# A change to a kernel

A Trainium2 kernel in raw Bass. Each change is traced through the code before it is run; then its result is given, and at the end why.

## The inputs

From the reference program:

~~~python
kernel_name = 'mk_adaln_d2_jaxref_r8_89d2e4'
~~~

The reference program's inputs, by name, type and shape:

~~~text
L0_attn_inputs: float32 [1, 2048, 128]
L0_attn_WQ: float32 [128, 128]
L0_attn_WK: float32 [128, 128]
L0_attn_WV: float32 [128, 128]
L0_ffn_Wr: float32 [128, 16]
L0_ffn_br: float32 [16]
L0_ffn_W1: float32 [16, 128, 512]
L0_ffn_b1: float32 [16, 512]
L0_ffn_W2: float32 [16, 512, 128]
L0_ffn_b2: float32 [16, 128]
L0_c: float32 [1, 128]
L0_wmod: float32 [128, 768]
L1_attn_W_qkvb: float32 [3088, 128]
L1_attn_W_o: float32 [128, 1024]
L1_attn_ln_g: float32 [128]
L1_attn_ln_b: float32 [128]
L1_ffn_gate_w: float32 [128, 16]
L1_ffn_gate_b: float32 [16]
L1_ffn_w1: float32 [16, 128, 176]
L1_ffn_b1: float32 [16, 176]
L1_ffn_w3: float32 [16, 128, 176]
L1_ffn_b3: float32 [16, 176]
L1_ffn_w2: float32 [16, 176, 128]
L1_ffn_b2: float32 [16, 128]
L1_ffn_sw1: float32 [128, 352]
L1_ffn_sb1: float32 [352]
L1_ffn_sw3: float32 [128, 352]
L1_ffn_sb3: float32 [352]
L1_ffn_sw2: float32 [352, 128]
L1_ffn_sb2: float32 [128]
L1_c: float32 [1, 128]
L1_wmod: float32 [128, 768]
~~~

## The kernel

This version passes the check below. Parts that the changes do not touch are left out, as marked.

~~~python
import functools
from contextlib import ExitStack
import concourse.bass as bass
from concourse import mybir
ALU = mybir.AluOpType
ACT = mybir.ActivationFunctionType
AX_X = mybir.AxisListType.X
F32 = mybir.dt.float32
BF16 = mybir.dt.bfloat16
I32 = mybir.dt.int32
U32 = mybir.dt.uint32
P = 128
# ... lines 13 to 17 left out
def settle(eng, passed):
    eng.sem_inc(passed, 1)
# ... lines 20 to 34 left out
def run_unrolled(n, ring, work, steps=None):
# ... lines 36 to 54 left out
def run_slots(eng, n, ring, work, look_up=None):
# ... lines 56 to 66 left out
def build(nc, x, WQ, WK, WV, Wr0, br0, W1, b1, W2, b2, c01, wmod0, wmod1,
          WqkvbT, WoT, ln_g, ln_b, Wr1, br1, w1, b1e, w3, b3e, w2, b2e,
          sw1, sb1, sw3, sb3, sw2, sb2, out):
    T, D = x.shape
    NT = T // P
# ... lines 72 to 83 left out
    PADT = T + 2 * BAND
    TOPK = 2
    NX = 16
    SLOTS = TOPK * T // P + E - 1
    REGION = T + P
# ... lines 89 to 92 left out
    assert D == P and T % (2 * P) == 0 and SLOTS <= P
    xs = [nc.dram_tensor(f"sorted_tokens_{l}", [ROWS, RW], F32, kind="Internal").ap() for l in range(2)]
    ys = [nc.dram_tensor(f"results_{l}", [TOPK * T, D], F32, kind="Internal").ap() for l in range(2)]
    with ExitStack() as ctx:
# ... lines 97 to 119 left out
        rows0 = late[:, 0:NT * TOPK * RW].rearrange("p (t k w) -> p t k w", t=NT, k=TOPK)
# ... lines 121 to 128 left out
        before = sb("before", [P, P], BF16)
        ones = sb("ones", [P, P], BF16)
        zeros = sb("zeros", [P, RW])
        result_row = sb("result_row", [P, NT, TOPK], I32)
# ... lines 133 to 136 left out
        real_tiles = sb("real_tiles", [1, 1], I32)
# ... lines 138 to 141 left out
        gates = sb("gates", [P, NT, TOPK])
# ... lines 143 to 148 left out
        rows_all = sb("rows", [P, NR * TOPK * RW])
        rows = rows_all[:, :].rearrange("p (b k w) -> p b k w", b=NR, k=TOPK)
# ... lines 151 to 188 left out
        xg = [work[:, RW * b:RW * b + RW] for b in range(NX)]
        yo = [work[:, 4736 + D * b:4736 + D * b + D] for b in range(NX)]
# ... lines 191 to 201 left out
        passed = sem("passed")
# ... lines 203 to 222 left out
        def ln_stats(dve, n, src, t, b):
            settle(dve, passed)
            dve.bn_stats(n["stats"][:, b % 2, :], src).then_inc(n["moments"], 1)
        def ln_moments(dve, n, t, b):
            dve.wait_ge(n["moments"], 2 * t + 1)
            settle(dve, passed)
# ... lines 229 to 252 left out
        def router(layer, ln, scale_shift, logits_ps, rank_ps, xT_ps):
            n = f"router{layer}_"
            kept = NT // 2 if layer else 2
            return {
# ... lines 257 to 269 left out
                "at": sb(n + "at", [P, NT // 2, 4], I32),
# ... lines 271 to 307 left out
        def pick_parts(dve, r):
            def add_bias(t, h, g, k):
                dve.wait_ge(r["logits"], t + 1)
                c = g if r["layer"] else h
                dve.tensor_tensor(r["lg"][:, c, :, :], r["logits_ps"],
                                  brB[:, r["layer"], :].unsqueeze(1).to_broadcast([P, 2, E]),
                                  ALU.add).then_inc(r["picked"], 1)
            def largest(t, h, g, k):
                dve.wait_ge(r["picked"], k + 1)
                settle(dve, passed)
# ... lines 318 to 320 left out
            def indices(t, h, g, k):
# ... lines 322 to 324 left out
                settle(dve, passed)
# ... lines 326 to 334 left out
            def one_hot(t, h, g, k):
                dve.wait_ge(r["picked"], k + 5)
                dve.tensor_tensor(r["hot"][:, h, :, :, :],
                                  expert_id[:, :].unsqueeze(1).unsqueeze(1).to_broadcast([P, 2, TOPK, E]),
                                  r["ti"][:, h, :, 0:TOPK].unsqueeze(3).to_broadcast([P, 2, TOPK, E]),
                                  ALU.is_equal).then_inc(r["picked"], 1)
            def both(t, h, g, k):
                dve.wait_ge(r["picked"], k + PICK[r["layer"]] - 1)
                after(dve, r["rank"], g - 1)
                dve.tensor_tensor(r["pick"][:, h, :, :], r["hot"][:, h, :, 0, :], r["hot"][:, h, :, 1, :],
                                  ALU.add).then_inc(r["picked"], 1)
# ... lines 346 to 373 left out
        def place_parts(dve, r):
            def by_expert(t, h, g, k):
                dve.wait_ge(r["rank"], g + 1)
                dve.tensor_tensor(r["rk"][:, h, :, :], r["rank_ps"],
                                  region_at[:, :].unsqueeze(1).to_broadcast([P, 2, E]),
                                  ALU.add).then_inc(r["placed"], 1)
                dve.tensor_tensor(macc[:, r["layer"], :, :], macc[:, r["layer"], :, :], r["pick"][:, h, :, :],
                                  ALU.add).then_inc(r["placed"], 1)
# ... lines 382 to 392 left out
            def summed(t, h, g, k):
                dve.wait_ge(r["placed"], k + 3)
                dve.reduce_max(r["at"][:, g, :],
# ... lines 396 to 408 left out
        def pool_double(pool, r, t, b):
            pool.wait_ge(r["ln"]["normed"], t + 1)
            settle(pool, passed)
            a = t % NR
            pool.tensor_copy(rows[:, a, 1, 0:D], rows[:, a, 0, 0:D]).then_inc(r["doubled"], 1)
            pool.tensor_copy(rows[:, a, :, D:D + 1].rearrange("p k a -> p (k a)").bitcast(I32),
                             result_row[:, bass.ds(t, 1), :].rearrange("p a k -> p (a k)")).then_inc(r["doubled"], 1)
# ... lines 416 to 421 left out
        router0 = router(0, ln2, (mcol[:, 0, 2:3], mcol[:, 0, 3:4]), *small,
# ... lines 423 to 430 left out
        routers = [router0, router1]
# ... lines 432 to 444 left out
        t_real = sem("t_real_slots")
        d_free = sem("d_work_free")
        z_sent = sem("zero_rows_sent")
        e_x = [sem(f"e_x{b}") for b in range(NX)]
        e_y = [sem(f"e_y{b}") for b in range(NX)]
        e_yb = sem("e_biased_result")
        e_xT, e_xTc, e_h, e_hb, e_hT, e_hTc, e_o, e_yo = (
            sem("e_xT"), sem("e_xTc"), sem("e_hidden"), sem("e_hb"), sem("e_hT"), sem("e_hTc"),
            sem("e_out"), sem("e_yo"))
# ... lines 454 to 468 left out
        def zero_rows(eng, engine, l, first, count):
            eng.wait_ge(t_counted, l + 1)
            for a in range(first, first + count, 8):
                n = table(engine, counts, 0, T)(a, 8)
                for i in range(8):
                    eng.dma_start(xs[l][bass.ds(n[i] + (a + i) * REGION, P), :], zeros[:, :]).then_inc(z_sent, 16)
        def table(engine, entries, at, top):
            def look_up(t, count):
                _, values = nc.values_load_multi_w_load_instructions(
                    entries[0:1, bass.ds(t + at, count)], engines=[engine], min_val=0, max_val=top,
                    skip_runtime_bounds_check_because="experts are made with a minimum against E - 1, rows and "
                                                      "counts come from the counts of at most T tokens")
                return values
            return look_up
        def uses(b):
            return len(range(b, SLOTS, NX))
        def hidden_half(b, c):
            return bank[:, 1 + 2 * (2 * c // C0) + b % 2, (c % (C0 // 2)) * P:(c % (C0 // 2) + 1) * P]
        def landed(l, t):
            return 32 * (t // NX) if l == 0 else 32 * uses(t % NX) + 16 * (t // NX)
        def moved(l, t):
            return 16 * (l * uses(t % NX) + t // NX)
        def all_row(ap, n):
            return ap.rearrange("(a n) -> a n", a=1).to_broadcast([P, n])
        def xt(t):
            return xres[:, bass.ds(t * D, D)]
        block = ctx.enter_context(nc.Block())
        @block.sync
        def _(sp):
# ... lines 498 to 526 left out
            for l in range(2):
                zero_rows(sp, mybir.EngineType.SP, l, 0, (E // 2, E)[l])
                sp.wait_ge(t_ready, l + 1)
                def rows_written():
                    sp.wait_ge(z_sent, 32 + 16 * E * (l + 1))
                    if l == 0:
                        for h in range(2):
                            sp.wait_ge(router0["sent"][h], SENT0)
# ... lines 535 to 537 left out
                def load(t, b, q, row):
                    if l or t >= NX:
                        after(sp, e_xT, l * SLOTS + t - NX + 1)
                        settle(sp, passed)
                        after(sp, e_y[b], moved(l, t))
                        settle(sp, passed)
                    sp.dma_start(xg[b], xs[l][bass.ds(row, P), :]).then_inc(e_x[b], 16)
                def load_expert(t):
# ... lines 546 to 548 left out
                    sp.dma_start(w1r[t % NW].rearrange("p (a h) -> p a h", a=1),
                                 W1[bass.ds(e, 1), :, :].rearrange("e d h -> d e h")).then_inc(e_x[t % NX], 16)
                place = table(mybir.EngineType.SP, tbl, 0, ROWS - P)
                if l == 0:
# ... lines 553 to 556 left out
                    for s in range(SLOTS + NW):
                        if s < SLOTS:
                            load(s, s % NX, s // NX, place(s, 1)[0])
# ... lines 560 to 564 left out
                else:
                    rows_written()
                    run_slots(sp, SLOTS, NX, [(0, None), (0, load)], place)
                def wait_real_results():
                    sp.wait_ge(t_real, l + 1)
                    n = sp.value_load(real_tiles[0:1, 0:1], min_val=NT * TOPK, max_val=SLOTS)
                    for b in range(NX):
                        sp.wait_ge(e_y[b], (n + (NX - 1 - b)) // NX * 16 + 16 * l * uses(b))
                        settle(sp, passed)
                def weights1(t, b, q):
                    e = bass.ds(t, 1)
# ... lines 576 to 585 left out
                def results(t, b, q):
                    if b % 2:
                        return
                    if not (isinstance(t, int) and t < 4):
                        sp.wait_ge(d_x, 2 * (t - 2))
                        settle(sp, passed)
                    to = yg_first[:, 2 * D * b:2 * D * (b + 2)] if t < 4 else big[:, ob + 2 * D * b:ob + 2 * D * (b + 2)]
                    sp.dma_start(to.rearrange("p (a e) -> p a e", a=2), pair_rows(0, t)).then_inc(d_g[b // 2], 16)
                def pair_rows(l, t):
                    return (ys[l].rearrange("(n k) d -> n (k d)", k=TOPK)[bass.ds(t * P, 2 * P), :]
                            .rearrange("(a p) e -> p a e", a=2))
                wait_real_results()
                if l == 0:
                    results(0, 0, 0)
                    results(2, 2, 0)
                    for b in range(NX):
                        sp.wait_ge(e_y[b], 16 * uses(b))
                    settle(sp, d_free)
                    sp.wait_ge(e_o, SLOTS)
                    sp.wait_ge(e_yo, SLOTS)
# ... lines 606 to 614 left out
                    for h in range(NT // 2):
                        sp.wait_ge(g_x, 2 * h + 2)
                        sp.dma_start(out[2 * h * P:2 * (h + 1) * P, :].rearrange("(a p) d -> p a d", a=2),
                                     xres[:, 2 * h * D:2 * (h + 1) * D].rearrange("p (a d) -> p a d", a=2)
                                     ).then_inc(g_st, 16)
            sp.wait_ge(g_st, 16 * (NT // 2))
            for b in range(NX):
                sp.wait_ge(e_y[b], 32 * uses(b))
        @block.gpsimd
        def _(pool):
            pool.memset(zeros[:, :], 0.0)
            pool.memset(eps[:, :], EPS)
            pool.memset(ones[:, :], 1.0)
            pool.memset(macc[:, :, :, :], 0.0)
            pool.memset(hT[:, 0:BAND], 0.0)
            pool.memset(hT[:, BAND + T:PADT], 0.0)
            pool.memset(kT[:, 0:BAND], 0.0)
            pool.memset(kT[:, BAND + T:PADT], 0.0)
            pool.memset(rows_all[:, :], 0.0)
            pool.memset(sm[:, :, WIN:WIN + 2], 0.0)
            pool.memset(pr[:, :, WIN + 1:2 * P], 0.0)
            pool.memset(work[:, 6020:6144], 0.0)
            pool.iota(result_row[:, :, :], [[TOPK * P, NT], [1, TOPK]], base=0, channel_multiplier=TOPK)
            pool.memset(ident[:, :], 0.0)
            pool.memset(band[:, :], 1.0)
            pool.memset(before[:, :], 1.0)
            pool.memset(upto[:, :], 1.0)
            pool.iota(expert_id[:, :], [[1, E]], base=0, channel_multiplier=0, allow_small_or_imprecise_dtypes=True)
            pool.iota(region_at[:, :], [[REGION, E]], base=0, channel_multiplier=0, allow_small_or_imprecise_dtypes=True)
            pool.iota(slot_id[:, :], [[0, 1]], base=0, channel_multiplier=1,
                      allow_small_or_imprecise_dtypes=True).then_inc(s_consts, 1)
            pool.wait_ge(s_consts, 1)
            pool.affine_select(out=ident[:, :], in_=ident[:, :], compare_op=ALU.not_equal, fill=1.0, base=0,
                               pattern=[[1, P]], channel_multiplier=-1)
            pool.affine_select(out=band[:, :], in_=band[:, :], compare_op=ALU.is_ge, fill=0.0, base=0,
                               pattern=[[1, WIN]], channel_multiplier=-1)
            pool.memset(zeros[:, D:D + 1].bitcast(I32), NOWHERE)
            pool.affine_select(out=before[:, :], in_=before[:, :], compare_op=ALU.is_ge, fill=0.0, base=-1,
                               pattern=[[1, P]], channel_multiplier=-1)
            pool.affine_select(out=upto[:, :], in_=upto[:, :], compare_op=ALU.is_ge, fill=0.0, base=0,
                               pattern=[[1, E]], channel_multiplier=-1).then_inc(s_consts, 1)
            pool.wait_ge(s_consts, 2)
            pool.affine_select(out=band[:, :], in_=band[:, :], compare_op=ALU.is_ge, fill=0.0, base=2 * BAND - 1,
                               pattern=[[-1, WIN]], channel_multiplier=1).then_inc(s_consts, 1)
            def ends_ready(half):
                pool.memset(ends_of[half][0:2 * BAND, :, D:D + 1], 1.0).then_inc(a_tail, 1)
            def tails(g):
                pool.wait_ge(a_v, g + 2)
                pool.tensor_copy(ends_of[g // 2][0:2 * BAND, 4 * (g % 2):4 * (g % 2) + 4, 0:D],
                                 V[0:2 * BAND, 4 * g + 1:4 * g + 5, 0:D]).then_inc(a_tail, 1)
            pool.memset(V[:, :, D:D + 1], 1.0).then_inc(a_tail, 1)
            pool.tensor_copy(rows0[:, :, :, D:D + 1].rearrange("p t k a -> p (t k a)").bitcast(I32),
                             result_row[:, :, :].rearrange("p t k -> p (t k)")).then_inc(a_tail, 1)
            ends_ready(0)
            tails(0)
            def send0(t, b, q):
                if b % 2 == 0:
                    return
                g = t // 2
                pool.wait_ge(ln2["normed"], t + 1)
                pool.wait_ge(router0["placed"], RANK * (g + 1))
                pool.wait_ge(router0["gated"], GATE * (g + 1))
                for i in range(2):
                    for k in range(TOPK):
                        c = 2 * i + k
                        pool.indirect_dma_start(xs[0], bass.IndirectOffsetOnAxis(router0["at"][:, g, c:c + 1], 0),
                                                rows0[:, t - 1 + i, k, :], None).then_inc(router0["sent"][b // 2], 16)
            tails(1)
            tails(2)
            ends_ready(1)
            send0(1, 1, 0)
            send0(3, 3, 0)
            tails(3)
            for t in range(5, NT, 2):
                send0(t, t % 4, t // 4)
            def scatter_results(l):
                def stage(t, b, q, e):
                    pool.wait_ge(e_yo, l * SLOTS + t + 1)
                    pool.indirect_dma_start(ys[l], bass.IndirectOffsetOnAxis(xg[b][:, D:D + 1].bitcast(I32), 0),
                                            yo[b], None,
# ... lines 695 to 700 stand in the diff
                    after(pool, d_x, 2 * t + k)
                    y = yg_first[:, 2 * D * b:2 * D * (b + 1)] if t < 4 else yg[b]
                    pool.tensor_tensor(xt(t), xt(t), y[:, k * D:(k + 1) * D], ALU.add).then_inc(d_x, 1)
            def product(t, b, q):
                pool.wait_ge(d_f, 2 * t + 2)
                f = ef[b % 2]
                pool.tensor_tensor(rf[b % 2][:, 0:HD], f[:, 0:HD], f[:, HD:2 * HD], ALU.mult).then_inc(d_qk, 1)
            def residual(t, b, q):
                pool.wait_ge(ln4["normed"], t + 1)
                pool.tensor_tensor(ya[b], ln4["xn"][b], lnG[:, 0, :], ALU.mult).then_inc(d_y, 1)
                pool.wait_ge(d_y, 3 * t + 1)
                pool.tensor_tensor(ya[b], ya[b], lnG[:, 1, :], ALU.add).then_inc(d_y, 1)
                pool.wait_ge(d_y, 3 * t + 2)
                pool.tensor_tensor(xt(t), xt(t), ya[b], ALU.add).then_inc(d_y, 1)
            def double1(t, b, q):
                pool_double(pool, router1, t, b)
            def send1(i):
                def stage(t, b, q):
                    if b % 2 == 0:
                        return
                    g = t // 2
                    pool.wait_ge(router1["placed"], RANK * (g + 1))
                    pool.wait_ge(router1["doubled"], 2 * (t + i) if i else 2 * t)
                    for k in range(TOPK):
                        c = 2 * i + k
                        pool.indirect_dma_start(xs[1], bass.IndirectOffsetOnAxis(router1["at"][:, g, c:c + 1], 0),
                                                rows[:, (t - 1 + i) % NR, k, :], None).then_inc(sent1(g), 16)
                return stage
            run_unrolled(NT, 4, [
                (5, residual), (0, add_results), (10, send1(0)), (6, double1), (3, product), (8, send1(1))])
            run_slots(pool, SLOTS, NX, [(0, scatter_results(1))])
        @block.scalar
        def _(act):
            act.dma_start(wmod[:, 0, :], wmod0).then_inc(ld_c, 16)
            act.preload_act_table_set("natural_log_exp_and_others")
            for k, w in ((1, WK), (2, WV)):
                act.dma_start(Wa[:, k, :], w).then_inc(ld_attn, 16)
            act.wait_ge(ld_silu, 16)
            act.activation(sc[:, 0, :], cT[:, :], ACT.Exp, scale=-1.0).then_inc(s_silu_act, 1)
            act.dma_start(wmod[:, 1, :], wmod1).then_inc(ld_c1, 16)
            act.dma_start(Wa[:, 0, :], WQ).then_inc(ld_attn, 16)
            act.wait_ge(s_consts, 3)
            def deviations(g):
                act.wait_ge(a_mv, 4 * (g + 1))
                act.activation(r1[:, 0, 4 * g:4 * g + 4], mv1[:, 4 * g:4 * g + 4, 1], ACT.Ln,
                               bias=eps[:, :]).then_inc(a_rstd, 1)
                act.wait_ge(a_rstd, 2 * g + 1)
                act.activation(r1[:, 1, 4 * g:4 * g + 4], r1[:, 0, 4 * g:4 * g + 4], ACT.Exp,
                               scale=-0.5).then_inc(a_rstd, 1)
            def hidden(g):
                act.wait_ge(a_xT, g + 1)
                act.activation(hT[:, 512 * g + BAND:512 * (g + 1) + BAND], bank[:, g % 2, :], ACT.Identity,
                               bias=mcol[:, 0, 0:1], scale=mcol[:, 0, 1:2]).then_inc(a_h, 1)
            def keys(g):
                act.wait_ge(a_kp, g + 1)
                act.copy(kT[:, 512 * g + BAND:512 * (g + 1) + BAND], bank[:, 2, :]).then_inc(a_k, 1)
            deviations(0)
            deviations(1)
            act.wait_ge(s_mod_ready, 2)
            hidden(0)
            deviations(2)
            hidden(1)
            deviations(3)
            keys(0)
            hidden(2)
            hidden(3)
            def beside(s):
                if s in (4, 5, 10):
                    keys({4: 1, 5: 2, 10: 3}[s])
            def queries(t, b, q):
                act.wait_ge(b_q, t + 1)
                after(act, b_s, t - 1)
                act.copy(qT[:, b % 2, :], bank[:, 0, 0:P]).then_inc(b_qT, 1)
            def exps(t, b, q):
                act.wait_ge(b_nm, t + 1)
                after(act, b_pT, t - 1)
                act.activation(pr[:, b % 2, 0:WIN + 1], sm[:, b % 2, 0:WIN + 1], ACT.Exp,
                               bias=st6[:, 2, b:b + 1]).then_inc(b_p, 1)
            def probs(t, b, q):
                act.wait_ge(b_pT, t + 1)
                after(act, b_o, t - 1)
                act.copy(pT[:, b % 2, :], bank[:, 3, 0:2 * P]).then_inc(b_pTc, 1)
            def modulate0(t, b, q):
                act_modulate(act, router0, t, b)
            def deviation2(t, b, q):
                ln_deviation(act, ln2, t, b)
            def exps0(t, b, q):
                act_exps(act, router0, t, b, q)
            run_led(NT, 4, [
                (3, probs), (2, exps), (0, queries), (5, modulate0), (4, deviation2), (6, exps0)], beside)
            def tokens(l, scale_shift):
                def stage(t, b, q, e):
                    act.wait_ge(e_xT, l * SLOTS + t + 1)
                    after(act, e_h, l * SLOTS + t - 1)
# ... lines 795 to 797 left out
            def relu(t, b, q, e):
                act.wait_ge(e_h, t + 1)
                after(act, e_o, t - 1)
                for c in range(C0 // 2):
                    last = act.activation(hbT[b % 2][:, c * P:(c + 1) * P], hidden_half(b, c), ACT.Relu,
                                          bias=b1c[:, bass.ds(e * C0 + c, 1)])
# ... lines 804 to 806 left out
            run_slots(act, SLOTS, NX, [(0, tokens(0, router0["ss"])), (0, None), (1, relu)],
# ... lines 808 to 895 left out
            for t in range(T // 512):
                shared_silu(t)
            def silu(t, b, q, e):
                act.wait_ge(e_hb, SLOTS + t + 1)
                after(act, e_hT, t - 1)
                act.activation(act1[b % 2], hb[b % 2][:, 0:H1], ACT.Silu).then_inc(e_silu, 1)
            def act_turned(t, b, q, e):
                act.wait_ge(e_hT, t + 1)
                act.wait_ge(e_o, SLOTS + t - 1)
                act.copy(hbT[b % 2][0:K1, 0:2 * P], bank[0:K1, 3 + b % 2, 0:2 * P]).then_inc(e_hTc, 1)
            run_slots(act, SLOTS, NX, [(2, silu), (0, tokens(1, router1["ss"])), (3, act_turned)])
# ... lines 907 to 910 left out
        def _(dve):
# ... lines 912 to 917 left out
            link(dve.tensor_scalar(sc[:, 1, :], sc[:, 0, :], 1.0, None, ALU.add))
# ... lines 919 to 921 left out
            def stats(g):
                dve.wait_ge(ld_x[g], 16)
                settle(dve, passed)
                for t in range(4 * g, 4 * g + 4):
                    dve.bn_stats(stats1[:, t, :], xt(t)).then_inc(a_st, 1)
            def moments(g):
                dve.wait_ge(a_st, 4 * (g + 1))
                settle(dve, passed)
                for t in range(4 * g, 4 * g + 4):
                    dve.bn_aggr(mv1[:, t, :], stats1[:, t, :]).then_inc(a_mv, 1)
            def columns(l):
# ... lines 933 to 935 left out
                dve.tensor_scalar(mcols[:, :, 1], cols[:, :, 1], 1.0, None, ALU.add).then_inc(s_mod_ready, 1)
            def gate_vectors(bk, first, last):
# ... lines 938 to 943 left out
                link(dve.scalar_tensor_tensor(gB[:, :, :, :].rearrange("p l k n -> p (l k) n")[:, c, :], gtmp[:, 2, c, :],
                                              -1.0, gtmp[:, 0, c, :], ALU.add, ALU.mult))
# ... lines 946 to 954 left out
            def scaled(g):
                dve.wait_ge(a_rstd, 2 * g + 2)
                after(dve, a_xT, g - 1)
                for t in range(4 * g, 4 * g + 4):
                    dve.tensor_scalar(xn1[:, t % 8, :], xt(t), mv1[:, t, 0:1], r1[:, 1, t:t + 1],
# ... lines 960 to 984 left out
            def window_sums():
# ... lines 986 to 988 left out
                dve.tensor_tensor(hwin[:, 0, :], even[:, :, 0], even[:, :, 1], ALU.add).then_inc(a_hs, 1)
                dve.wait_ge(a_hs, NT // 4 + 2)
                dve.scalar_tensor_tensor(hwin[:, 1, :], hwin[:, 0, :], htot[:, :],
                                         hblk[:, 1:2 * NT + 1].rearrange("p (t k) -> p t k", k=2)[:, :, 1],
                                         ALU.subtract, ALU.add).then_inc(a_hs, 1)
            dve.wait_ge(s_consts, 3)
            def outside_rows(g):
                half = g // 2
                dve.wait_ge(a_w, g + 1)
                if g % 2 == 0:
                    dve.wait_ge(a_tail, 3)
                    dve.memset(ends_of[half][2 * BAND:2 * BAND + 1, :, D:D + 1], float(T - WIN)).then_inc(a_wr, 1)
# ... lines 1001 to 1020 left out
            def masked(t, b, q):
                dve.wait_ge(b_s, t + 1)
                after(dve, b_p, t - 1)
                settle(dve, passed)
# ... lines 1025 to 1032 left out
            def add_attended(t, b, q):
                dve.wait_ge(b_inv, t + 1)
                dve.scalar_tensor_tensor(xt(t), bank[:, 4, 0:D], st6[:, 1, b:b + 1], xt(t),
                                         ALU.mult, ALU.add).then_inc(b_x, 1)
            def measure2(t, b, q):
                dve.wait_ge(b_x, t + 1)
                ln_stats(dve, ln2, xt(t), t, b)
            def moments2(t, b, q):
                ln_moments(dve, ln2, t, b)
            def norm2(t, b, q):
                dve.wait_ge(ln2["rstd"], 2 * t + 2)
                dve.tensor_scalar(rows0[:, t, :, 0:D], xt(t).unsqueeze(1).to_broadcast([P, TOPK, D]),
                                  ln2["mv"][:, b, 0:1], ln2["r"][:, b, 1:2],
                                  ALU.subtract, ALU.mult).then_inc(ln2["normed"], 1)
            picks, places = pick_parts(dve, router0), place_parts(dve, router0)
# ... lines 1048 to 1055 left out
            def tiles_of_experts(l):
# ... lines 1057 to 1059 left out
                step(1, dve.tensor_scalar(tiles_int[:, 0, :], by_row, float(P - 1), None, ALU.add))
                step(2, dve.tensor_scalar(tiles_int[:, 1, :], tiles_int[:, 0, :], 7, None, ALU.logical_shift_right))
                step(3, dve.tensor_copy(tiles_per[:, :], tiles_int[:, 1, :]))
            def places_of_slots(l):
# ... lines 1064 to 1071 left out
                step(10, dve.scalar_tensor_tensor(slot_vals[:, 0:1], sl[:, 0:1], float(REGION), sl[:, 2:3],
                                                  ALU.mult, ALU.add))
# ... lines 1074 to 1078 left out
            def count_real_slots(l):
                dve.tensor_copy(real_tiles[:, :], cumt[0:1, 0, E - 1:E]).then_inc(t_real, 1)
# ... lines 1081 to 1084 left out
            def relu_half(t, b, q, e):
                dve.wait_ge(e_h, t + 1)
                after(dve, e_o, t - 1)
                for c in range(C0 // 2, C0):
                    last = dve.tensor_scalar(hbT[b % 2][:, c * P:(c + 1) * P], hidden_half(b, c),
                                             b1c[:, bass.ds(e * C0 + c, 1)], 0.0, ALU.add, ALU.max)
                last.then_inc(e_hb, 1)
            def biased(t, b, q, e):
                dve.wait_ge(e_h, SLOTS + t + 1)
                after(dve, e_act, t - 1)
                dve.tensor_tensor(hb[b % 2][:, 0:2 * H1], bank[:, 1 + b % 2, 0:2 * H1],
                                  bias_big[:, bass.ds(e * 2 * H1, 2 * H1)], ALU.add).then_inc(e_hb, 1)
            def result(t, b, q, e):
                dve.wait_ge(e_o, t + 1)
                after(dve, e_yo, t - 1)
                dve.tensor_tensor(yb[b % 2], bank[:, 5 + b % 2, 0:D], b2B[:, bass.ds(e * D, D)],
                                  ALU.add).then_inc(e_yb, 1)
            def gated_result(t, b, q, e):
                dve.wait_ge(e_yb, t + 1)
                after(dve, e_y[b], moved(0, t))
                dve.scalar_tensor_tensor(yo[b], yb[b % 2], xg[b][:, D + 1:D + 2], gB[:, 0, 1, :],
                                         ALU.mult, ALU.mult).then_inc(e_yo, 1)
# ... lines 1107 to 1111 left out
            run_slots(dve, SLOTS, NX, [(3, result), (0, None), (3, gated_result), (1, relu_half)], experts)
            def layer1_constants(t, b, q):
# ... lines 1114 to 1118 left out
                link(dve.tensor_scalar(cent[:, :], ident[:, :], -1.0 / D, None, ALU.add))
                link(dve.reduce_sum(wo_sums[:, :], Wo[:, :, :], AX_X))
                link(dve.scalar_tensor_tensor(Wo[:, :, :], wo_sums[:, :].unsqueeze(2).to_broadcast([P, HD // P, D]), -1.0 / D,
                                              Wo[:, :, :], ALU.mult, ALU.add))
# ... lines 1123 to 1125 left out
            def measure3(t, b, q):
                dve.wait_ge(d_x, 2 * t + 2)
                ln_stats(dve, ln3, xt(t), t, b)
            def feature(k):
                def stage(t, b, q):
                    dve.wait_ge(d_e, 4 * t + 2 * k + 2)
                    dve.scalar_tensor_tensor(ef[b % 2][:, k * HD:(k + 1) * HD],
                                             bank[:, 2 * k:2 * k + 2, :].rearrange("p a n -> p (a n)"), 0.0,
                                             ef[b % 2][:, k * HD:(k + 1) * HD], ALU.max, ALU.add).then_inc(d_f, 1)
# ... lines 1135 to 1141 left out
            def sigmoid_product(t, b, q):
                dve.wait_ge(d_eb, 3 * t + 3)
                dve.wait_ge(d_sum, DS * t + 2)
                dve.scalar_tensor_tensor(sums[:, 2, :], eb[:, b % 2, 3, :], 1.0, sums[:, 1, :], ALU.add, ALU.mult
# ... lines 1146 to 1170 left out
            def measure5(t, b, q):
                dve.wait_ge(d_y, 3 * t + 3)
                ln_stats(dve, ln5, xt(t), t, b)
            def norm5(t, b, q):
                wait_rows_sent(dve, t)
                ln_scale(dve, ln5, xt(t), t, b)
            def moments3(t, b, q):
                ln_moments(dve, ln3, t, b)
            def scale3(t, b, q):
                after(dve, d_xT, t - 1)
                ln_scale(dve, ln3, xt(t), t, b)
# ... lines 1182 to 1190 left out
            def shared_kept(c):
                m = SC[c][1]
                dve.wait_ge(f_h, 2 * c + 2)
                dve.tensor_scalar(sh_gated[0][c][0:m, :], bank[0:m, 2 * c + 1, :], sb13[0:m, 1, c:c + 1], None,
                                  ALU.add).then_inc(f_g, 1)
            def shared_gate(t, c):
# ... lines 1197 to 1202 left out
                else:
                    after(dve, f_o, t - 1)
                    dve.wait_ge(f_h, 2 * (len(SC) * t + c) + 2)
                    dve.scalar_tensor_tensor(sh_gated[t % 2][c][0:m, :], bank[0:m, 2 * c + 1, :], sb13[0:m, 1, c:c + 1],
                                             sh_silu[c][0:m, :], ALU.add, ALU.mult).then_inc(f_g, 1)
            def shared_add(t):
                dve.wait_ge(f_o, t + 1)
                xi = xres[:, t * 512:(t + 1) * 512]
                dve.tensor_tensor(xi, xi, bank[:, 6, :], ALU.add).then_inc(f_x, 1)
# ... lines 1212 to 1214 left out
            top_dx = router1["dx"][:, NT * E:NT * (E + TOPK)].rearrange("p (t k) -> p t k", k=TOPK)
            def gate_differences():
                dve.tensor_tensor(dx1, lg1, top1[:, :, 0:1].to_broadcast([P, NT, E]), ALU.subtract
                                  ).then_inc(router1["gated"], 1)
                dve.tensor_tensor(top_dx, top1[:, :, 0:TOPK], top1[:, :, 0:1].to_broadcast([P, NT, TOPK]), ALU.subtract
# ... lines 1220 to 1259 left out
            def result1(t, b, q, e):
                dve.wait_ge(e_o, SLOTS + t + 1)
                after(dve, e_yo, SLOTS + t - 1)
                dve.tensor_tensor(yb[b % 2], bank[:, 5 + b % 2, 0:D], b2B[:, bass.ds(e * D, D)],
                                  ALU.add).then_inc(e_yb, 1)
            def scaled_result1(t, b, q, e):
                dve.wait_ge(e_yb, SLOTS + t + 1)
                after(dve, e_y[b], moved(1, t))
                dve.tensor_tensor(yo[b], yb[b % 2], gB[:, 1, 1, :], ALU.mult).then_inc(e_yo, 1)
# ... lines 1269 to 1271 left out
            run_slots(dve, SLOTS, NX, [(5, result1), (1, biased), (5, scaled_result1), (2, gated), (0, None)], experts)
            ex1 = router1["ex"][:, 0:NT * E].rearrange("p (t e) -> p t e", e=E)
            top_ex = router1["ex"][:, NT * E:NT * (E + TOPK)].rearrange("p (t k) -> p t k", k=TOPK)
# ... lines 1275 to 1279 left out
            dve.tensor_tensor(gates[:, :, :], top_ex, router1["se"][:, 1, :].unsqueeze(2).to_broadcast([P, NT, TOPK]),
                              ALU.mult).then_inc(router1["gated"], 1)
            dve.wait_ge(router1["gated"], 5)
            def add_result(t, k):
                y = y_all[:, (2 * t + k) * D:(2 * t + k + 1) * D]
                dve.scalar_tensor_tensor(xt(t), y, gates[:, t, k:k + 1], xt(t),
                                         ALU.mult, ALU.add).then_inc((g_first, g_x)[k], 1)
# ... lines 1287 to 1294 left out
        def _(pe):
# ... lines 1296 to 1338 left out
            def beside(s):
# ... lines 1340 to 1366 left out
                elif s == 12:
                    pe.wait_ge(a_k, 4)
                    pe.matmul(bank[0:2 * BAND, 2, 0:D], hT[:, T:T + 2 * BAND], Wa[:, 2, :],
# ... lines 1370 to 1381 left out
            def query(t, b, q):
# ... lines 1383 to 1385 left out
                pe.matmul(bank[:, 0, 0:P], Wa[:, 0, :], hT[:, bass.ds(t * P + BAND, P)],
                          start=True, stop=True).then_inc(b_q, 1)
            def score(t, b, q):
# ... lines 1389 to 1391 left out
                pe.matmul(bank[:, 1, 0:WIN], qT[:, b % 2, :], kT[:, bass.ds(t * P, WIN)],
# ... lines 1393 to 1411 left out
            def router_turn0(t, b, q):
                pe_transpose(pe, router0, t, b)
            def router_logits0(t, b, q):
                if b % 2 == 0 and t >= 2:
                    pe.wait_ge(router0["picked"], PICK[0] * (t // 2 - 1) + 1)
                pe_logits(pe, router0, t, b)
            def rank0(t, b, q):
                if t == 1:
                    pe.wait_ge(a_v, 4)
                pe_rank(pe, router0, t, b, q)
# ... lines 1422 to 1445 left out
            def slot_turn(l):
                def stage(t, b, q, e):
                    pe.wait_ge(e_x[b], landed(l, t) + (32 if l == 0 else 16))
                    after(pe, e_xTc, l * SLOTS + t - 1)
# ... lines 1450 to 1459 left out
            def slot_hidden1(t, b, q, e):
                pe.wait_ge(e_xTc, SLOTS + t + 1)
                after(pe, e_hb, SLOTS + t - 1)
                pe.matmul(bank[:, 1 + b % 2, 0:2 * H1], xgT[b % 2], w13s[:, bass.ds(e * 2 * H1, 2 * H1)],
                          start=True, stop=True).then_inc(e_h, 1)
            def slot_out(t, b, q, e):
# ... lines 1466 to 1468 left out
                for c in range(C0):
                    last = pe.matmul(bank[:, 5 + b % 2, 0:D], hbT[b % 2][:, c * P:(c + 1) * P],
                                     W2s[:, bass.ds(e * H0 + c * D, D)], start=(c == 0), stop=(c == C0 - 1))
# ... lines 1472 to 1475 left out
            run_slots(pe, SLOTS, NX, [(0, slot_turn(0)), (1, slot_hidden), (2, slot_out), (0, None)], experts)
            pe.wait_ge(e_yo, SLOTS)
# ... lines 1478 to 1595 left out
            pe.wait_ge(f_x, T // 512)
            pe.wait_ge(t_ready, 2)
            def slot_turn_act(t, b, q, e):
                pe.wait_ge(e_act, t + 1)
                after(pe, e_hTc, SLOTS + t - 1)
# ... lines 1601 to 1604 left out
            def slot_out1(t, b, q, e):
                pe.wait_ge(e_hTc, SLOTS + t + 1)
                after(pe, e_yb, SLOTS + t - 1)
                for c in range(2):
                    last = pe.matmul(bank[:, 5 + b % 2, 0:D], hbT[b % 2][0:K1, c * P:(c + 1) * P],
                                     w2s[:, bass.ds(e * 2 * D + c * D, D)], start=(c == 0), stop=(c == 1))
                last.then_inc(e_o, 1)
            pe.wait_ge(ld_w1, 96 * E)
            run_slots(pe, SLOTS, NX, [(1, slot_hidden1), (0, None), (0, slot_turn(1)), (3, slot_turn_act),
                                      (4, slot_out1)], experts)
def kernel(**inputs):
# ... lines 1616 to 1619 left out
    T, D = a["L0_attn_inputs"].shape[1:]
# ... lines 1621 to 1624 left out
    arrays = {
        "x": a["L0_attn_inputs"].reshape(T, D), "WQ": a["L0_attn_WQ"], "WK": a["L0_attn_WK"], "WV": a["L0_attn_WV"],
# ... lines 1627 to 1630 left out
        "WqkvbT": np.concatenate(blocks, axis=0).T, "WoT": a["L1_attn_W_o"].T,
# ... lines 1632 to 1643 left out
    args["out"] = nc.dram_tensor("out_x", (T, D), F32, kind="ExternalOutput").ap()
    build(nc, **args)
    r = run_bass_kernel_spmd(nc, [feed], core_ids=[0])
    return r.results[0]["out_x"].reshape(1, T, D)
~~~

## The check

Each version is built for the chip and then run in the instruction-level simulator with its race detector on. The run must end, and the outputs must be finite and agree with the reference within bounds. A version can fail by a data race, a semaphore race, a deadlock, NaN or inf, wrong values, a read of memory that it has not written, or a refusal by the build. The simulator fills memory that was never written with NaN and refuses most reads of bytes that still belong to an earlier tile.

## Change 1, to the kernel above

~~~diff
--- before.py
+++ after.py
@@ -695,6 +695,11 @@
                                             bounds_check=TOPK * T - 1, oob_is_err=False).then_inc(e_y[b], 16)
                 return stage
             run_slots(pool, SLOTS, NX, [(0, scatter_results(0))])
+            pool.wait_ge(t_real, 1)
+            n = pool.value_load(real_tiles[0:1, 0:1], min_val=NT * TOPK, max_val=SLOTS)
+            for b in range(NX):
+                pool.wait_ge(e_y[b], (n + (NX - 1 - b)) // NX * 16)
+                settle(pool, passed)
             def add_results(t, b, q):
                 pool.wait_ge(d_g[b // 2], 16 * (q + 1))
                 for k in range(TOPK):
~~~

### Trace

1. The diff has one hunk, on the gpsimd queue between `run_slots(pool, SLOTS, NX, [(0, scatter_results(0))])` and `def add_results`. It adds `pool.wait_ge(t_real, 1)`, a `value_load` of `real_tiles[0:1, 0:1]` into a Pool register, and sixteen pairs of `pool.wait_ge(e_y[b], (n + (NX - 1 - b)) // NX * 16)` and `settle(pool, passed)`. It touches semaphores `t_real`, `e_y[0..15]` and `passed`, and reads the SBUF buffer `real_tiles`. No PSUM bank, shape or tile changes.

2. Who writes `real_tiles`? `count_real_slots(l)` on the vector queue: `dve.tensor_copy(real_tiles[:, :], cumt[0:1, 0, E - 1:E]).then_inc(t_real, 1)`. The SP queue reads it after `sp.wait_ge(t_real, l + 1)`. Pool's wait for 1 orders the layer 0 write before the new read, as the increment rides on the writing instruction.

3. Is the new read ordered before the layer 1 write of `real_tiles`? That write is `count_real_slots(1)`, whose call site is left out. Layer 1 counting needs router1's picks for all tokens, which follow `residual` on Pool: `measure5` waits `d_y >= 3 * t + 3`, and `d_y` is incremented by Pool after the new block in program order. The chain is Pool load, Pool residual, `d_y`, DVE `measure5`, router1, count. `value_load` loads a register that the next waits consume, so it finishes before later Pool instructions issue. The access is ordered both by time and by dependency.

4. Which waits on `e_y[b]` are met? `gated_result` and `load` use `moved(l, t)`; SP uses the same expression plus `16 * l * uses(b)`; at layer 0 it is identical to the new one. With `n` real tiles, slot b has ceil((n - b) / 16) real uses: n = 40, b = 0 gives 55 // 16 = 3 (0, 16, 32); b = 8 gives 47 // 16 = 2 (8, 24); b = 7 gives 48 // 16 = 3 (7, 23, 39). Those counts are right, and never exceed `uses(b)`, since n <= SLOTS.

5. Can the wait deadlock? Pool issued all SLOTS scatters of layer 0 before, each with `then_inc(e_y[b], 16)`, so every `e_y[b]` reaches `16 * uses(b)` without Pool's further help. Its input `e_yo` comes from DVE, PE and ACT, none of which waits there on Pool's later work in printed lines. SP's `results(0)` and `results(2)` depend on the same semaphores and are not upstream. `t_real` for layer 0 is counted before slots complete: where `count_real_slots(0)` is called is left out, but it is on DVE and SP needs it before any `results`, which Pool's `add_results` needs through `d_g`. If DVE called it behind work waiting on `add_results`, the passing code would already stop.

6. Can `e_y[b]` have several increments in flight, so that an intermediate count is a semaphore race? The Trainium skill's DMA page warns that two DMAs in flight on one semaphore may fill one another's count. For b with a third slot beyond n, the wait for 16·real uses precedes the final DMA's completion. For example n = 40, SLOTS = 47 if T = 2048 and E = 16: b = 8 waits 32, but the third use, slot 40, may already have issued, adding up to 16. Is use 3 issued only after use 2 completes? `gated_result` waits `after(dve, e_y[b], moved(0, t))`, which is 16 * (t // 16) for t = 40, i.e. 32, before writing `yo[b]` and incrementing `e_yo`, and Pool's scatter of t waits on `e_yo`. So scatter 40 starts after 32 has been reached, and at 32 both earlier DMAs are complete. Each use is serialized; the wait is not ambiguous.

7. What does `settle(pool, passed)` do? It is `eng.sem_inc(passed, 1)`, put after a wait on a semaphore that rises beyond the awaited value, as on SP, DVE and Pool in `pool_double`. Pool already increments `passed` there, and no printed line waits on it. Layer 1's later increments on `e_y[b]` come from Pool itself, after this block. The `t_real` wait has no settle, but neither does SP's; its next increment is ordered by step 3's chain.

8. Is the load legal? `value_load` runs on SP with the same operand, and `pool.value_load` is an engine form of it. A register-valued `wait_ge` is used by SP. `n` as a Python name is local to the gpsimd function; `table` uses its own `n`, and `pool_double` has none. `NT`, `TOPK`, `SLOTS`, `NX` are in scope. Register pressure of sixteen expressions on Pool is transient, as on SP.

9. Weighing: the block only delays Pool until real results have landed, which SP's gate already requires for `d_g`. The riskiest access is the read of `real_tiles`, closed by `pool.wait_ge(t_real, 1)` before it and the `d_y` chain after. The forecast is a pass, with some doubt over unseen register budgets and detector treatment on Pool.

Verdict before the run: it passes the check (chance of passing: 80 in 100).

### Result

The version passed the check.

## Why change 1 passed

A near version failed with a data race:

~~~text
RaceCondition: Single-core race (core 0)
READ(results_0) without proper synchronization with prior op WRITE(results_0) that updates e_y5 to 48, but this READ only waited on e_y5 >= 32. Both are SDMA packets (numbered per (queue, engine) ring, over the whole run, in the order their producers registered them): prior is packet #69 on SWDGE queue 0 (qPoolDynamic) engine 0; current is packet #79 on SWDGE queue 0 (qPoolDynamic) engine 1: different SDMA engines of one queue, and nothing but a waited semaphore orders packets across engines. Remedy: wait the earlier DMA's semaphore before issuing the later one, or keep every packet of one des [cut]
[cut]
~~~

From that version to this one:

~~~diff
--- before.py
+++ after.py
@@ -696,6 +696,9 @@
                 return stage
             run_slots(pool, SLOTS, NX, [(0, scatter_results(0))])
-            pool.wait_ge(e_yo, SLOTS)
-            pool.indirect_dma_start(xt(0), None, ys[0], bass.IndirectOffsetOnAxis(router0['at'][:, 0, 0:1], 0), bounds_check=TOPK * T - 1, oob_is_err=False, compute_op=ALU.add).then_inc(e_y[0], 16)
+            pool.wait_ge(t_real, 1)
+            n = pool.value_load(real_tiles[0:1, 0:1], min_val=NT * TOPK, max_val=SLOTS)
+            for b in range(NX):
+                pool.wait_ge(e_y[b], (n + (NX - 1 - b)) // NX * 16)
+                settle(pool, passed)
             def add_results(t, b, q):
                 pool.wait_ge(d_g[b // 2], 16 * (q + 1))
~~~

The added lines only wait, load a register and bump `passed`, so two points could break. The first is the read of `real_tiles`: `count_real_slots` writes it with `.then_inc(t_real, 1)`, and `pool.wait_ge(t_real, 1)` precedes the load. The second is a threshold that can be passed early or never reached. Pool has already issued every layer 0 scatter, each adding 16 to its `e_y[b]`, and the largest threshold, at n = SLOTS, is `16 * uses(b)`, so every wait can be met. `gated_result` holds `after(dve, e_y[b], moved(0, t))` before it increments `e_yo`, and the scatter waits on `e_yo`, so uses of one slot follow each other and a threshold marks completed DMAs.

The near version read `ys[0]` on Pool after only `pool.wait_ge(e_yo, SLOTS)`. That count says the result rows were computed, not that the scatters landed. The message names it: the read of `results_0` had waited on `e_y5 >= 32` while the write raises `e_y5` to 48. The passing version removes that indirect DMA, so Pool has no early read of `results_0` here. SP's printed reads follow its own `wait_real_results()`. The deciding rule is from the DMA skill page: a DMA that reads an earlier DMA's bytes must wait on that DMA's completion semaphore.

On a chip. No chip run of this version is shown, and a pass in the simulator leaves that open.

The trace in hindsight. Steps 4, 5 and 6 decided it: thresholds no higher than `16 * uses(b)`, scatters issued beforehand, and uses serialized through `moved(0, t)`. Recounted for n = 40: 55 // 16 = 3, 47 // 16 = 2 and 48 // 16 = 3 hold. Step 8 has one slip: the printed `table` has no `n`; it is `zero_rows` that assigns one, and that name is local too, so the conclusion stands. Step 3's chain to the layer 1 count, and step 5's place of `count_real_slots(0)`, rested on left-out lines; step 6's T = 2048 and E = 16 were assumed. The pass settles for the simulator the doubts over Pool's registers and the detector.

To carry over. When waits on DMA semaphores are added to a queue, check that each threshold is reachable without that queue's further help and, where it is an intermediate count, that the uses it counts finish before later ones start; a count of computed rows, such as `e_yo`, does not order a read behind the scatters.
